# A change to a kernel

A Trainium2 kernel in raw Bass. Each change is traced through the code before it is run; then its result is given, and at the end why.

## The kernel

This version passes the check below. Parts that the changes do not touch are left out, as marked.

~~~python
from contextlib import ExitStack
import numpy as np
import concourse.bass as bass
from concourse import mybir
F32 = mybir.dt.float32
BF16 = mybir.dt.bfloat16
F16 = mybir.dt.float16
I32 = mybir.dt.int32
ALU = mybir.AluOpType
ACT = mybir.ActivationFunctionType
AX = mybir.AxisListType
P = 128
N, D = 12501, 128
E = 150000
EP = 125
EC = E // EP
R = 256
NB = -(-N // R)
NBLK = NB * R // P
FULL, LAST = N // P, N % P
BG = 7
CHUNKS = [112, 176, 256, 320, 336]
assert sum(CHUNKS) == EC and NB % BG == 0
W = 4
RING = 4
PW = 4
AHEAD = 2
ROUND = W * RING
PTURN = PW * RING
CAPS = [-(-((EP * c + NB * (P - 1)) // P) // ROUND) * ROUND for c in CHUNKS]
CMAX, CAPMAX = max(CHUNKS), max(CAPS)
TILES = sum(CAPS)
TPAD = TILES + ROUND
TILE0 = [sum(CAPS[:k]) for k in range(len(CAPS) + 1)]
COL0 = [sum(CHUNKS[:k]) for k in range(len(CHUNKS) + 1)]
K = len(CHUNKS)
MID = CAPMAX // 2
LO = 11
COLBITS = 14
QT = -(-CAPMAX // P)
B, L = 1024, 50
ST = B // P
OBW = 512
OB = -(-N // OBW)
OG = 5
SG = 4
SGS = [(l, min(SG, L - l)) for l in range(0, L, SG)]
NG = len(SGS)
GL = 10
PIECES = 7
TR = NBLK // SG
W_K, EPS = 12.0, 1e-12
assert OB == 5 * OG and NBLK % PIECES == 0 and ST % 2 == 0
def build(nc, x, out):
    ctx = ExitStack()
    with ctx:
        def sb(name, shape, dt):
            return ctx.enter_context(nc.sbuf_tensor(name, shape, dt))
        def sem(name):
            return ctx.enter_context(nc.semaphore(name))
        WORDS = 48640
        arena = sb("arena", [P, WORDS], F32)
        top = [0]
        def view(words, shape, dt, at=None, parts=P):
            start = top[0] if at is None else at
            if at is None:
                top[0] += words
            assert start + words <= WORDS, (start, words)
            v = arena[0:parts, start:start + words]
            if dt is not F32:
                v = v.bitcast(dt)
            names = " ".join("abcd"[:len(shape)])
            sizes = {"abcd"[n]: s for n, s in enumerate(shape)}
            if len(shape) > 1:
                v = v.rearrange(f"p ({names}) -> p {names}", **sizes)
            return v
        ACCW = NBLK * D
        acc = view(ACCW, [ACCW], F32)[:, 0:NBLK * D]
# ... lines 79 to 82 left out
        CPAD = CMAX + AHEAD * PW
        lo, hi, v1, v2, v3, qf, tf, t0, t1, pk = (view(CPAD, [CPAD], F32 if n < 7 else I32) for n in range(10))
# ... lines 85 to 92 left out
        ohq = view(RING * PW * P // 2, [RING, PW, P], BF16)
        ohi = view(RING * PW * 2 * P // 2, [RING, PW, 2 * P], F16)
# ... lines 95 to 98 left out
        idx_s = view(TPAD, [TPAD], I32)
        row_s = view(TPAD, [TPAD], F32)
        val_s = view(TPAD, [TPAD], F32)
        gath = view(RING * W * D, [RING, W, D], F32)
        hot = view(2 * W * R, [2, W, R], F32)
        total = view(ACCW, [ACCW], F32, at=low)
# ... lines 105 to 115 left out
        scrap = view(ST * L, [ST, L], F32)
        assert top[0] <= high
        top[0] = high
        seq_t = view(2 * SG * P, [2, SG * P], F32)
        gate = view(2 * SG * P, [2, SG * P], F32)
        turn_in = view(2 * SG * P, [2, SG, P], F32)
        square = view(D, [D], F32)
        hs = view(SG * D, [SG, D], F32)
        hs_n = view(D, [D], F32)
        hs_t = view(P, [P], F32)
        hs_w = view(P, [P], F32)
        sess = view(SG * D, [SG, D], F32)
        sess_n = view(D, [D], F32)
# ... lines 129 to 139 left out
        tab = sb("tab", [1, TPAD], I32)
# ... lines 141 to 148 left out
        row_ss, row_n = sb("row_ss", [P, NBLK], F32), sb("row_n", [P, NBLK], F32)
        ss, root, rsc = sb("ss", [P, 2], F32), sb("root", [P, 2], F32), sb("rsc", [P, 2], F32)
        iota_q = sb("iota_q", [P, P], BF16)
# ... lines 152 to 158 left out
        def bank(name):
            return ctx.enter_context(nc.psum_tensor(name, [P, 512], F32))
        ps_idx, ps_val = bank("ps_idx"), bank("ps_val")
        ps_rank = [bank("ps_rank0"), bank("ps_rank1")]
        ps_app = [ctx.enter_context(nc.psum_tensor(f"ps_app{n}", [P, W, R], F32)) for n in range(2)]
        s_rows, s_cols, s_vals = sem("rows_in"), sem("cols_in"), sem("vals_in")
        s_const = sem("constants_made")
# ... lines 166 to 182 left out
        s_hot = sem("rows_onehot")
# ... lines 184 to 186 left out
        s_clear = sem("accumulator_clear")
# ... lines 188 to 194 left out
        s_ids = sem("session_ids_in")
        s_total = sem("total_begun")
        s_feat = sem("features_in")
        s_comb = sem("combined_made")
        s_combw = sem("combined_stored")
        s_sel = sem("indices_selected")
        s_rss = sem("row_squares")
        s_rroot = sem("row_roots")
        s_scaled = sem("rows_scaled")
        s_turned = sem("rows_turned")
        s_norm = sem("rows_placed")
        s_sidx = sem("session_indices")
        s_seq = [[sem(f"seq{n}_{q}") for q in range(L // GL)] for n in range(2)]
# ... lines 208 to 214 left out
        s_used = sem("places_used")
# ... lines 216 to 237 left out
        h1 = nc.dram_tensor("h1_rows", [NBLK * P, D], F32, kind="Internal").ap()
        comb = nc.dram_tensor("combined_rows", [NBLK * P, D], F32, kind="Internal").ap()
# ... lines 240 to 245 left out
        def wait(eng, s, value):
            if not isinstance(value, int) or value > 0:
                eng.wait_ge(s, value)
        def session_steps(eng, step):
            step(0, 0, False, None)
            step(1, 1, True, None)
            with eng.Fori(0, (ST - 2) // 2) as i:
                step(2 * i + 2, 0, True, (i, 0))
                step(2 * i + 3, 1, True, (i, 1))
            step(ST, 0, True, (ST // 2 - 1, 0))
            step(ST + 1, 1, False, (ST // 2 - 1, 1))
        def score_blocks(g):
            return range(max(0, 2 * g - 2), 2 * g if g + 1 < NG else OB)
        def score_block(c, j):
            i, par = c
            n = OB * par + j
            return n % 2, OB * i + n // 2 + 1, j * OBW, min(OBW, N - j * OBW)
        def evacuate_scores(eng, mine, c, j):
            i, par = c
            b, n, at, w = score_block(c, j)
            if b != mine:
                return
            q, m = j // OG, OG * par + j // OG
            eng.wait_ge(s_sc[b], n)
            eng.wait_ge(s_rsc, 2 * i + par + 1)
            eng.wait_ge(s_free, 2 * OG * i + m + 1)
            dst = stage[:, m % 2, (j % OG) * OBW:(j % OG) * OBW + w]
            scale = rsc[:, par:par + 1]
            if mine:
                ins = eng.activation(dst, ps_score[b][:, 0:w], ACT.Copy, scale=scale)
            else:
                ins = eng.tensor_scalar(dst, ps_score[b][:, 0:w], scale, None, ALU.mult)
            ins.then_inc(s_scev[b], 1)
# ... lines 279 to 282 left out
        hot_base = [sum(phases[:n]) + 2 * n for n in range(K + 2)]
# ... lines 284 to 286 left out
        block = ctx.enter_context(nc.Block())
        def loop(eng, count, body, start=0):
            if count > start:
                with eng.Fori(start, count) as i:
                    body(i)
        def merged(eng, k, apply_turn, perm_turn):
            a = CAPS[k] // ROUND
            p = CHUNKS[k + 1] // PTURN if k + 1 < K else 0
            both = min(a, p)
            def two(i):
                for h in range(RING):
                    apply_turn(k, i, h)
                    perm_turn(k + 1, i, h)
            loop(eng, both, two)
            loop(eng, a, lambda i: [apply_turn(k, i, h) for h in range(RING)], both)
            loop(eng, p, lambda i: [perm_turn(k + 1, i, h) for h in range(RING)], both)
        @block.sync
        def _(sp):
            sp.dma_start(rows[0:EP, :], x["row"].rearrange("(p j) -> p j", p=EP)).then_inc(s_rows, 16)
            sp.dma_start(cols[0:EP, :], x["col"].rearrange("(p j) -> p j", p=EP)).then_inc(s_cols, 16)
            sp.dma_start(vals[0:EP, :], x["val"].rearrange("(p j) -> p j", p=EP)).then_inc(s_vals, 16)
            for t, src in ((w1a, x["w1"][0:P, :]), (w1b, x["w1"][P:2 * P, :]), (g1, x["g1"]), (g2, x["g2"]),
                           (pos, x["emb"][0:L, :]), (w2, x["w2"])):
                sp.dma_start(t[:], src).then_inc(s_w, 16)
            sp.dma_start(gb[:], x["gb"].rearrange("(p a) -> p a", a=1)).then_inc(s_w, 16)
            def load_table(dst, src, s):
                v = dst.rearrange("p (b d) -> p b d", d=D)
                sp.dma_start(v[:, 0:FULL, :], src[0:FULL * P, :].rearrange("(b p) d -> p b d", p=P)).then_inc(s, 16)
                sp.dma_start(v[0:LAST, FULL, :], src[FULL * P:N, :]).then_inc(s, 16)
            sp.wait_ge(s_sorted, 1)
            load_table(total, x["emb"], s_emb)
            for dst, src in ((items_i, "items"), (alias_i, "alias"), (inputs_i, "inputs")):
                sp.dma_start(dst, x[src].rearrange("(t p) l -> p t l", p=P)).then_inc(s_ids, 16)
            sp.wait_ge(s_h1, 1)
            sp.dma_start(h1.rearrange("(b p) d -> p b d", p=P),
                         acc.rearrange("p (b d) -> p b d", d=D)).then_inc(s_h1w, 16)
            sp.wait_ge(s_h1w, 16)
            sp.wait_ge(s_total, 1)
            load_table(acc, x["feat"], s_feat)
            comb_v = comb.rearrange("(b p) d -> p b d", p=P)
            for q in range(PIECES):
                w = NBLK // PIECES
                sp.wait_ge(s_comb, q + 1)
                sp.dma_start(comb_v[:, q * w:q * w + w, :],
                             acc[:, q * w * D:(q + 1) * w * D].rearrange("p (b d) -> p b d", d=D)).then_inc(s_combw, 16)
            sp.sem_inc(s_free, 2)
            def store_scores(c):
                i, par = c
                for q in range(OB // OG):
                    m = OG * par + q
                    j = q * OG + OG - 1
                    n = OB * par + j
                    sp.wait_ge(s_scev[0], OB * i + n // 2 + 2)
                    sp.sem_inc(s_staged, 1)
                    sp.wait_ge(s_scev[1], OB * i + (n + 1) // 2 + 1)
                    sp.sem_inc(s_staged, 1)
                    w = min(OG * OBW, N - q * OG * OBW)
                    sp.dma_start(out[bass.ds((2 * i + par) * P, P), q * OG * OBW:q * OG * OBW + w],
                                 stage[:, m % 2, 0:w]).then_inc(s_out[m % 2], 16)
                    sp.wait_ge(s_out[m % 2], 16 * (OG * i + m // 2 + 1))
                    sp.sem_inc(s_free, 1)
            with sp.Fori(0, ST // 2) as i:
                store_scores((i, 0))
                store_scores((i, 1))
        @block.gpsimd
        def _(pool):
            kw = dict(allow_small_or_imprecise_dtypes=True)
            pool.iota(iota_q[:], [[1, P]], base=0, channel_multiplier=0, **kw).then_inc(s_const, 1)
            pool.iota(iota_t[:], [[1, CAPMAX]], base=-MID, channel_multiplier=0, **kw).then_inc(s_const, 1)
            pool.iota(iota_r[:], [[1, R]], base=0, channel_multiplier=0, **kw).then_inc(s_const, 1)
            pool.iota(iota_tq[:], [[P, QT]], base=0, channel_multiplier=1, **kw).then_inc(s_const, 1)
            pool.memset(ones_f[:], 1.0).then_inc(s_cz, 1)
            pool.memset(zero_b[:], 0.0).then_inc(s_cz, 1)
            pool.memset(ident[:], 0.0).then_inc(s_cz, 1)
            pool.wait_ge(s_cz, 3)
            pool.affine_select(out=ident[:], in_=ident[:], compare_op=ALU.not_equal, fill=1.0,
                               base=0, pattern=[[-1, P]], channel_multiplier=1).then_inc(s_const, 1)
            pool.affine_select(out=below[:], in_=ones_f[:], compare_op=ALU.is_ge, fill=0.0,
                               base=-1, pattern=[[1, P]], channel_multiplier=-1).then_inc(s_const, 1)
            for k in range(K + 1):
                table = x["emb"] if k < K else h1
                if k == K:
                    pool.wait_ge(s_h1w, 16)
                def turn(i):
                    for h in range(RING):
                        pool.wait_ge(s_idx, idx_base[k] + i * RING + h + 1)
                        pool.sem_inc(s_cz, 1)
                        for u in range(W):
                            n = h * W + u
                            pool.indirect_dma_start(
                                out=gath[:, h, u, :], out_offset=None, in_=table[:, :],
                                in_offset=bass.IndirectOffsetOnAxis(ap=iring[:, n:n + 1], axis=0),
                            ).then_inc(s_g[h], 16)
                loop(pool, phases[k] // RING, turn)
            pool.wait_ge(s_combw, 16 * PIECES)
            with pool.Fori(0, ST // 2) as i:
                for par in range(2):
                    pool.wait_ge(s_sidx, 2 * i + par + 1)
                    pool.sem_inc(s_cz, 1)
                    for l in range(L):
                        if l % GL == 0:
                            pool.wait_ge(s_used, (2 * i + par) * (L // GL) + l // GL + 1)
                            pool.sem_inc(s_cz, 1)
                        pool.indirect_dma_start(
                            out=seq[par][:, l, :], out_offset=None, in_=comb[:, :],
                            in_offset=bass.IndirectOffsetOnAxis(ap=idx50[:, par, l:l + 1], axis=0),
                        ).then_inc(s_seq[par][l // GL], 16)
        CONSTS = 6
        @block.vector
        def _(dve):
            steps = [0]
            def link(ins):
                steps[0] = steps[0] + 1
                ins.then_inc(s_dve, 1)
                dve.wait_ge(s_dve, steps[0])
# ... lines 402 to 425 left out
            def rank(k):
                c, e = CHUNKS[k], slice(0, EP)
                oh2, seen2 = (v[e, 0:NB * c].rearrange("p (b c) -> p b c", c=c) for v in (oh, seen))
                def onehot(i):
                    for u in range(BG):
                        dve.tensor_scalar(oh2[:, bass.ds(i * BG + u, 1), :].rearrange("p a c -> p (a c)"),
                                          binb[e, 0:c], iota_r[e, bass.ds(i * BG + u, 1)], None,
                                          ALU.is_equal).then_inc(s_oh, 1)
                loop(dve, NB // BG, onehot)
                dve.wait_ge(s_oh, (k + 1) * NB)
                link(dve.tensor_tensor_scan(seen[e, 0:NB * c], ones_f[e, 0:1].to_broadcast([EP, NB * c]),
                                            oh[e, 0:NB * c], 0.0, ALU.mult, ALU.add))
                link(dve.tensor_copy(upto[e, :].unsqueeze(2), seen2[:, :, c - 1:c]))
                dve.tensor_copy(hist[e, 0:1], upto[e, 0:1])
                link(dve.tensor_tensor(hist[e, 1:NB], upto[e, 1:NB], upto[e, 0:NB - 1], ALU.subtract))
                dve.sem_inc(s_hist, 1)
                link(dve.tensor_tensor(upto[e, :], hist[e, :], upto[e, :], ALU.subtract))
                dve.wait_ge(s_cum, k + 1)
                link(dve.tensor_scalar(tiles_i[:], ps_rank[1][:, 0:NB], float(P - 1), None, ALU.add))
                link(dve.tensor_scalar(tiles_i[:], tiles_i[:], 7, None, ALU.arith_shift_right))
                link(dve.tensor_copy(tiles_f[:], tiles_i[:]))
                link(dve.tensor_tensor_scan(tiles_inc[:], ones_f[:, 0:NB], tiles_f[:], 0.0, ALU.mult, ALU.add))
                link(dve.tensor_tensor(base[:], tiles_inc[:], tiles_f[:], ALU.subtract))
                link(dve.tensor_scalar(base[:], base[:], float(P), -1.0, ALU.mult, ALU.add))
                link(dve.tensor_tensor(base[e, :], base[e, :], ps_rank[1][e, NB:2 * NB], ALU.add))
                link(dve.tensor_tensor(base[e, :], base[e, :], upto[e, :], ALU.add))
                link(dve.tensor_tensor(past[:], iota_tq[:].unsqueeze(2).to_broadcast([P, QT, NB - 1]),
                                       tiles_inc[:, 0:NB - 1].unsqueeze(1).to_broadcast([P, QT, NB - 1]),
                                       ALU.is_ge))
                link(dve.tensor_reduce(bin_of[:], past[:], AX.X, ALU.add))
                dve.tensor_scalar(bin_of[:], bin_of[:], float(R), None, ALU.mult).then_inc(s_binof, 1)
                def pick(i):
                    for u in range(BG):
                        dve.wait_ge(s_pickf, k * NB + i * BG + u + 1)
                        b = bass.ds(i * BG + u, 1)
                        dve.scalar_tensor_tensor(out=picked[e, u, 0:c],
                                                 in0=seen2[:, b, :].rearrange("p a c -> p (a c)"), scalar=base[e, b],
                                                 in1=oh2[:, b, :].rearrange("p a c -> p (a c)"),
                                                 op0=ALU.add, op1=ALU.mult).then_inc(s_pick, 1)
                loop(dve, NB // BG, pick)
                dve.wait_ge(s_row1, k + 1)
                dve.tensor_copy(tab[0:1, TILE0[k]:TILE0[k + 1]], ps_rank[1][0:1, 0:CAPS[k]])
                dve.wait_ge(s_rank, k + 1)
                link(dve.tensor_copy(pk[e, 0:c], ps_rank[0][e, 0:c]))
                link(dve.tensor_scalar(t0[e, 0:c], pk[e, 0:c], 7, None, ALU.arith_shift_right))
                link(dve.tensor_scalar(t1[e, 0:c], pk[e, 0:c], P - 1, None, ALU.bitwise_and))
                dve.tensor_scalar(tf[e, 0:c], t0[e, 0:c], float(-MID), None, ALU.add)
                link(dve.tensor_copy(qf[e, 0:c], t1[e, 0:c]))
            def make_unit(at0, n, cap):
                e = slice(0, EP)
                for u in range(PW):
                    at = bass.ds(at0 + u, 1)
                    dve.tensor_scalar(ohq[e, n, u, :], iota_q[e, :], qf[e, at], None, ALU.is_equal)
                    dve.tensor_scalar(ohi[e, n, u, 0:P], iota_q[e, :], qf[e, at], lo[e, at],
                                      ALU.is_equal, ALU.mult)
                    ins = dve.tensor_scalar(oht[e, n, u, 0:cap], iota_t[e, 0:cap], tf[e, at], None,
                                            ALU.is_equal)
                ins.then_inc(s_pd, 1)
            def start_perm(k):
                for n in range(AHEAD):
                    make_unit(n * PW, n, CAPS[k])
            def perm_turn(k, i, h):
                dve.wait_ge(s_pm, unit_base[k] + i * RING + h + 1)
                make_unit(i * PTURN + (h + AHEAD) * PW, (h + AHEAD) % RING, CAPS[k])
            def evacuate(k):
                cap, at = CAPS[k], slice(TILE0[k], TILE0[k + 1])
                dve.wait_ge(s_pz, k + 1)
                dve.wait_ge(s_pd, made_base[k + 1])
                word = arena[:, word_at:word_at + cap].bitcast(I32)
                part = arena[:, part_at:part_at + cap].bitcast(I32)
                link(dve.tensor_scalar(word, ps_idx[:, 0:cap], 64.0, None, ALU.mult))
                link(dve.tensor_scalar(idx_s[:, at], word, (1 << COLBITS) - 1, None, ALU.bitwise_and))
                link(dve.tensor_scalar(part, word, COLBITS, None, ALU.arith_shift_right))
                link(dve.tensor_copy(row_s[:, at], part))
                link(dve.tensor_copy(val_s[:, at], ps_val[:, 0:cap]))
                dve.sem_inc(s_ev, 1)
            def fill(t, h):
                dve.tensor_copy(iring[:, h * W:h * W + W], idx_s[:, bass.ds(t, W)]).then_inc(s_idx, 1)
            def make_hot(t, n, u):
                at = bass.ds(t, 1)
                return dve.tensor_scalar(hot[:, n, u, :], iota_r[:], row_s[:, at], val_s[:, at],
                                         ALU.is_equal, ALU.mult)
            def start_apply(k):
                first = TILE0[k] if k < K else 0
                if k:
                    dve.wait_ge(s_idx, idx_base[k])
                    dve.wait_ge(s_hot, hot_base[k])
                for h in range(RING):
                    fill(first + h * W, h)
                for n in range(2):
                    for u in range(W):
                        ins = make_hot(first + n * W + u, n, u)
                    ins.then_inc(s_hot, 1)
            regs = [[dve.alloc_register(f"bin_{h}_{u}") for u in range(W)] for h in range(RING)]
            def apply_turn(k, i, h):
                n = h % 2
                first = TILE0[k] if k < K else 0
                t = i * ROUND + (first + h * W)
                done = mm_base[k] * W
                dve.load(regs[h], tab[0:1, bass.ds(t, W)])
                offs = [dve.snap(r, min_val=0, max_val=(NB - 1) * R) for r in regs[h]]
                dve.wait_ge(s_mm, mm_base[k] + i * RING + h + 1)
                fill(t + ROUND, h)
                for u in range(W):
                    part = target(k)[:, bass.ds(offs[u], R)]
                    dve.wait_ge(s_acc, 1 + done + i * ROUND + h * W + u)
                    ins = dve.tensor_tensor(part, part, ps_app[n][:, u, :], ALU.add)
                    ins.then_inc(s_acc, 1)
                    last = make_hot(t + 2 * W + u, n, u)
                last.then_inc(s_hot, 1)
                dve.wait_ge(s_acc, 1 + done + i * ROUND + h * W + W)
                dve.sem_inc(s_add, 1)
            def target(k):
                return acc if k < K else total
            for v in (lo, qf, tf):
                link(dve.memset(v[0:EP, :], 0.0))
            link(dve.memset(acc, 0.0))
            link(dve.memset(idx_s, 0))
            link(dve.memset(row_s, 0.0))
            link(dve.memset(val_s, 0.0))
            link(dve.memset(tab[:], 0))
            dve.sem_inc(s_acc, 1)
            dve.sem_inc(s_add, 2)
            dve.wait_ge(s_const, CONSTS)
            prep(0)
            rank(0)
            start_perm(0)
            loop(dve, CHUNKS[0] // PTURN, lambda i: [perm_turn(0, i, h) for h in range(RING)])
            evacuate(0)
            for k in range(K):
                start_apply(k)
                if k + 1 < K:
                    prep(k + 1)
                    rank(k + 1)
                    start_perm(k + 1)
# ... lines 561 to 567 left out
            dve.wait_ge(s_emb, 32)
            dve.tensor_tensor(total, total, acc, ALU.add).then_inc(s_total, 1)
            dve.wait_ge(s_ids, 48)
            link(dve.tensor_copy(items_f, items_i))
# ... lines 572 to 582 left out
            def select(i):
                dve.wait_ge(s_sel, ST * i + 1)
                for t in range(ST):
                    dve.scalar_tensor_tensor(out=scrap[:, t, :], in0=iota_r[:, 0:L], scalar=alias_f[:, t, bass.ds(i, 1)],
                                             in1=items_f[:, t, :], op0=ALU.is_equal, op1=ALU.mult,
                                             accum_out=idx_f[:, t, bass.ds(i, 1)]).then_inc(s_sel, 1)
            loop(dve, L, lambda i: [select(i), [apply_turn(K, i, h) for h in range(RING)]])
            loop(dve, phases[K] // RING, lambda i: [apply_turn(K, i, h) for h in range(RING)], L)
            dve.wait_ge(s_sel, 1 + ST * L)
            dve.wait_ge(s_feat, 32)
            w = NBLK // PIECES * D
            for q in range(PIECES):
                at = slice(q * w, q * w + w)
                dve.scalar_tensor_tensor(out=acc[:, at], in0=total[:, at], scalar=1.0 / 3, in1=acc[:, at],
                                         op0=ALU.mult, op1=ALU.add).then_inc(s_comb, 1)
            def fill_session(t, par):
                dve.tensor_copy(idx50[:, par, :], idx_f[:, t, :] if isinstance(t, int) else
                                idx_f[:, bass.ds(t, 1), :].rearrange("p a l -> p (a l)")).then_inc(s_sidx, 1)
            fill_session(0, 0)
            dve.wait_ge(s_combw, 16 * PIECES)
            fill_session(1, 1)
            dve.wait_ge(s_rroot, 1)
            link(dve.tensor_scalar(row_n[:], row_n[:], 1.0 / 3, EPS, ALU.mult, ALU.max))
            link(dve.reciprocal(row_n[:], row_n[:]))
            link(dve.tensor_scalar(row_n[:], row_n[:], 1.0 / 3, None, ALU.mult))
            total3 = total.rearrange("p (b d) -> p b d", d=D)
            def scale_rows(first, count, n, r):
                wait(dve, s_turned, r - 1)
                dve.tensor_tensor(turn_in[:, n, 0:count, :], total3[:, bass.ds(first, count), :],
                                  row_n[:, bass.ds(first, count)].unsqueeze(2).to_broadcast([P, count, D]),
                                  ALU.mult).then_inc(s_scaled, 1)
            scale_rows(0, SG, 0, 0)
            scale_rows(SG, SG, 1, 1)
            def scale_two(i):
                for n in range(2):
                    scale_rows(i * 2 * SG + n * SG, SG, n, 2 * i + n)
# ... lines 619 to 634 left out
            def join(sums, s, before):
                dve.wait_ge(s, before + NG)
                h = SG // 2
                dve.tensor_tensor(sums[:, 0:h, :], sums[:, 0:h, :], sums[:, h:SG, :], ALU.add).then_inc(s_join, 1)
            def step(t, par, gated, c):
                first = not (isinstance(t, int) and t >= ST)
                def gather_side(g):
                    dve.wait_ge(s_tr, t * NG + g + 1)
                    add_places(hs, seq[par], lambda l: mask[:, bass.ds(t, 1), l], g, s_hsl, t * NG,
                               s_hsn, t)
                def gate_side(g):
                    l0, wl = SGS[g]
                    dve.wait_ge(s_bt, (t - 1) * NG + g + 1)
                    at = slice(l0, l0 + wl)
                    dve.tensor_tensor(beta[:, at], ps_beta[g % 2][:, at],
                                      mask[:, bass.ds(t - 1, 1), at].rearrange("p a l -> p (a l)"),
                                      ALU.mult).then_inc(s_beta, 1)
                    dve.wait_ge(s_beta, (t - 1) * NG + g + 1)
                    add_places(sess, seq[1 - par], lambda l: beta[:, l:l + 1], g, s_sel_l, (t - 1) * NG,
                               s_sess, t - 1)
                    for q in range(L // GL):
                        if l0 < (q + 1) * GL <= l0 + wl:
                            dve.wait_ge(s_sel_l, (t - 1) * NG + g + 1)
                            dve.sem_inc(s_used, 1)
                def gate_input(g):
                    l0, wl = SGS[g]
                    if g == 0:
                        dve.wait_ge(s_hwc, t)
                    dve.wait_ge(s_z, (t - 1) * NG + g + 1)
                    wait(dve, s_bt, (t - 1) * NG + g - 1)
                    dve.tensor_tensor(gate[:, ((1 - par) * NG + g) % 2, 0:wl * P].rearrange("p (l s) -> p l s", s=P),
                                      ps_hid[0][:, 0:wl * P].rearrange("p (l s) -> p l s", s=P),
                                      hs_w.unsqueeze(1).to_broadcast([P, wl, P]), ALU.add).then_inc(s_zin, 1)
# ... lines 668 to 673 left out
                    if first:
                        gather_side(g)
                    if gated and g > 1:
                        gate_side(g - 2)
                if gated:
                    gate_input(NG - 1)
                if first:
                    join(hs, s_hsl, t * NG)
                    dve.wait_ge(s_join, t + max(0, t - 1) + 1 if isinstance(t, int) else 2 * t)
                    dve.tensor_tensor(hs[:, 0, :], hs[:, 0, :], hs[:, 1, :], ALU.add).then_inc(s_hsum, 1)
                    dve.wait_ge(s_hsum, t + 1)
                    wait(dve, s_ht, t)
                    dve.tensor_scalar(hs_n, hs[:, 0, :], cinv[:, bass.ds(t, 1)], None, ALU.mult).then_inc(s_hsn, 1)
                if gated:
                    gate_side(NG - 2)
                    gate_side(NG - 1)
                    join(sess, s_sel_l, (t - 1) * NG)
                    dve.wait_ge(s_join, min(t + 1, ST) + t if isinstance(t, int) else 2 * t + 1)
                    wait(dve, s_sst, t - 1)
                    dve.tensor_tensor(sess_n, sess[:, 0, :], sess[:, 1, :], ALU.add).then_inc(s_sess, 1)
                    dve.wait_ge(s_sess, t)
                    dve.scalar_tensor_tensor(out=sess_sq, in0=sess_n, scalar=1.0, in1=sess_n, op0=ALU.mult,
                                             op1=ALU.mult, accum_out=ss[:, 1 - par:2 - par]).then_inc(s_ss, 1)
                if first and not (isinstance(t, int) and t + 2 > ST):
                    fill_session(t + 2, par)
                if gated:
                    r = rsc[:, 1 - par:2 - par]
                    dve.wait_ge(s_root, t)
                    dve.tensor_scalar(r, root[:, 1 - par:2 - par], EPS, None, ALU.max).then_inc(s_rsteps, 1)
                    dve.wait_ge(s_rsteps, 2 * t - 1)
                    dve.reciprocal(r, r).then_inc(s_rsteps, 1)
                    dve.wait_ge(s_rsteps, 2 * t)
                    dve.tensor_scalar(r, r, W_K, None, ALU.mult).then_inc(s_rsc, 1)
            dve.sem_inc(s_used, 2 * (L // GL))
            dve.sem_inc(s_scev[0], 1)
            session_steps(dve, step)
        @block.tensor
        def _(pe):
            pe.wait_ge(s_const, CONSTS)
            pe.sem_inc(s_pm, RING - AHEAD)
            pe.sem_inc(s_pickf, BG)
# ... lines 715 to 721 left out
            def rank(k):
                c, e = CHUNKS[k], slice(0, EP)
                pe.wait_ge(s_hist, k + 1)
                pe.matmul(ps_rank[1][:, 0:NB], ones_f[e, :], hist[e, :], start=True, stop=True)
                pe.matmul(ps_rank[1][:, NB:2 * NB], below[e, :], hist[e, :], start=True,
                          stop=True).then_inc(s_cum, 1)
                pe.wait_ge(s_binof, k + 1)
                for q in range(-(-CAPS[k] // P)):
                    w = min(P, CAPS[k] - q * P)
                    ins = pe.matmul(ps_rank[1][0:1, q * P:q * P + w], bin_of[:, q:q + 1], ident[:, 0:w],
                                    start=True, stop=True)
                ins.then_inc(s_row1, 1)
                dst = ps_rank[0][e, 0:c]
                pe.matmul(dst, zero_b[:, e], iota_t[:, 0:c], start=True, stop=False, skip_group_check=True)
                def add_picks(i):
                    for u in range(BG):
                        pe.wait_ge(s_pick, k * NB + i * BG + u + 1)
                        pe.matmul(dst, ident[e, e], picked[e, u, 0:c], start=False, stop=False,
                                  skip_group_check=True).then_inc(s_pickf, 1)
                loop(pe, NB // BG, add_picks)
                pe.matmul(dst, zero_b[:, e], iota_t[:, 0:c], start=False, stop=True,
                          skip_group_check=True).then_inc(s_rank, 1)
            def open_banks(k):
                if k:
                    pe.wait_ge(s_ev, k)
                for b in (ps_idx, ps_val):
                    pe.matmul(b[:, 0:CAPS[k]], zero_b[:, :], iota_t[:, 0:CAPS[k]], start=True, stop=False,
                              skip_group_check=True)
            def perm_turn(k, i, h):
                n, cap = h, CAPS[k]
                pe.wait_ge(s_pa, unit_base[k] + i * RING + h + 1)
                for u in range(PW):
                    o = oht[0:EP, n, u, 0:cap]
                    for m in range(2):
                        pe.matmul(ps_idx[:, 0:cap], ohi[0:EP, n, u, m * P:m * P + P], o,
                                  start=False, stop=False, skip_group_check=True)
                    for m in range(3):
                        ins = pe.matmul(ps_val[:, 0:cap], ohv[0:EP, n, u, m * P:m * P + P], o,
                                        start=False, stop=False, skip_group_check=True)
                ins.then_inc(s_pm, 1)
            def close_banks(k):
                for b in (ps_idx, ps_val):
                    ins = pe.matmul(b[:, 0:CAPS[k]], zero_b[:, :], iota_t[:, 0:CAPS[k]], start=False, stop=True,
                                    skip_group_check=True)
                ins.then_inc(s_pz, 1)
            def apply_turn(k, i, h):
                n = h % 2
                used = mm_base[k] // RING * 64
                pe.wait_ge(s_hot, hot_base[k] + i * RING + h + 1)
                pe.wait_ge(s_g[h], used + i * 64 + 64)
                pe.wait_ge(s_add, mm_base[k] + i * RING + h + 1)
                for u in range(W):
                    for r in range(R // P):
                        ins = pe.matmul(ps_app[n][:, u, r * P:r * P + P], hot[:, n, u, r * P:r * P + P],
                                        gath[:, h, u, :], start=True, stop=True)
                ins.then_inc(s_mm, 1)
# ... lines 778 to 789 left out
            def turn_rows(count, n, r):
                pe.wait_ge(s_scaled, r + 1)
                wait(pe, s_norm, r - 1)
                for b in range(count):
                    ins = pe.transpose(ps_turn[n][:, b * P:b * P + P], turn_in[:, n, b, :], ident[:])
                ins.then_inc(s_turned, 1)
# ... lines 796 to 800 left out
            def scores(c, j):
                i, par = c
                b, n, at, w = score_block(c, j)
                if j == 0:
                    pe.wait_ge(s_sstc, 2 * i + par + 1)
                pe.wait_ge(s_scev[b], n)
                pe.matmul(ps_score[b][:, 0:w], sess_t[:, par, :], total[:, at:at + w],
                          start=True, stop=True).then_inc(s_sc[b], 1)
            def step(t, par, gated, c):
                first = not (isinstance(t, int) and t >= ST)
                half = t // 2 if isinstance(t, int) else c[0] + 1
                def turn(g):
                    l0, wl = SGS[g]
                    n = (par * NG + g) % 2
                    wait(pe, s_seqt, t * NG + g - 1)
                    for l in range(l0, l0 + wl):
                        if l % GL == 0:
                            pe.wait_ge(s_seq[par][l // GL], (half + 1) * (16 * GL))
                        ins = pe.transpose(ps_turn[n][:, (l - l0) * P:(l - l0 + 1) * P], seq[par][:, l, :], ident[:])
                    ins.then_inc(s_tr, 1)
                def hidden(g):
                    l0, wl = SGS[g]
                    pe.wait_ge(s_seqt, t * NG + g + 1)
                    wait(pe, s_tanh, t * NG + g)
                    pe.matmul(ps_hid[1][:, 0:wl * P], w1b[:], seq_t[:, (par * NG + g) % 2, 0:wl * P],
                              start=True, stop=True).then_inc(s_m1, 1)
                def gate_input(g):
                    l0, wl = SGS[g]
                    pe.wait_ge(s_tanh, (t - 1) * NG + g + 1)
                    wait(pe, s_zin, (t - 1) * NG + g)
                    pe.matmul(ps_hid[0][:, 0:wl * P], g1_t[:], nh[:, l0 * P:(l0 + wl) * P], start=True,
                              stop=True).then_inc(s_z, 1)
                def weigh(g):
                    l0, wl = SGS[g]
                    pe.wait_ge(s_gate, (t - 1) * NG + g + 1)
                    if g >= 2:
                        pe.wait_ge(s_beta, (t - 1) * NG + g - 1)
                    n = ((1 - par) * NG + g) % 2
                    for l in range(l0, l0 + wl):
                        ins = pe.matmul(ps_beta[g % 2][:, l:l + 1], gate[:, n, (l - l0) * P:(l - l0 + 1) * P], w2[:],
                                        start=True, stop=True)
                    ins.then_inc(s_bt, 1)
                for g in range(NG):
                    if c:
                        for j in score_blocks(g):
                            scores(c, j)
                    if first:
                        turn(g)
                    if first and g:
                        hidden(g - 1)
                    if gated:
                        gate_input(g)
                    if c and g == 0:
                        pe.wait_ge(s_sess, t - 1)
                        pe.transpose(ps_sess, sess_n, ident[:]).then_inc(s_sst, 1)
                    if gated and g == 0:
                        pe.wait_ge(s_hsn, t)
                        pe.transpose(ps_mean, hs_n, ident[:]).then_inc(s_ht, 1)
                        pe.wait_ge(s_htc, t)
                        pe.matmul(ps_hw, g2_t[:], hs_t, start=True, stop=True).then_inc(s_hw, 1)
                    if gated and g > 1:
                        weigh(g - 2)
                if first:
                    hidden(NG - 1)
                if gated:
                    weigh(NG - 2)
                    weigh(NG - 1)
            session_steps(pe, step)
        @block.scalar
        def _(act):
            def perm_turn(k, i, h):
                n, e = h, slice(0, EP)
                act.wait_ge(s_pd, made_base[k] + i * RING + h + 1)
                for u in range(PW):
                    at = bass.ds(i * PTURN + h * PW + u, 1)
                    act.activation(ohi[e, n, u, P:2 * P], ohq[e, n, u, :], ACT.Copy, scale=hi[e, at])
                    for m, v in enumerate((v1, v2, v3)):
                        ins = act.activation(ohv[e, n, u, m * P:m * P + P], ohq[e, n, u, :], ACT.Copy,
                                             scale=v[e, at])
                ins.then_inc(s_pa, 1)
            act.wait_ge(s_wt, 1)
            act.activation(g1_t[:], ps_app[0][:, 0, 0:P], ACT.Copy).then_inc(s_wtc, 1)
            act.activation(g2_t[:], ps_app[0][:, 0, P:2 * P], ACT.Copy).then_inc(s_wtc, 1)
            act.activation(pos_t[:], ps_app[0][:, 1, 0:L], ACT.Copy).then_inc(s_wtc, 1)
            act.wait_ge(s_wt, 2)
            act.activation(pos_w[:], ps_app[0][:, 1, L:2 * L], ACT.Copy).then_inc(s_wtc, 1)
            for k in range(K):
                loop(act, CHUNKS[k] // PTURN, lambda i: [perm_turn(k, i, h) for h in range(RING)])
            act.wait_ge(s_comb, PIECES)
            total3 = total.rearrange("p (b d) -> p b d", d=D)
            act.sem_inc(s_rss, 1)
            def squares(i):
                act.wait_ge(s_rss, i + 1)
                act.activation(square, total3[:, bass.ds(i, 1), :].rearrange("p a d -> p (a d)"), ACT.Square,
                               accum_out=row_ss[:, bass.ds(i, 1)]).then_inc(s_rss, 1)
            loop(act, NBLK, squares)
            act.wait_ge(s_rss, NBLK + 1)
            act.activation(row_n[:], row_ss[:], ACT.Sqrt).then_inc(s_rroot, 1)
            def place(first, count, n, r):
                act.wait_ge(s_turned, r + 1)
                act.activation(total[:, bass.ds(first * P, count * P)], ps_turn[n][:, 0:count * P],
                               ACT.Copy).then_inc(s_norm, 1)
            loop(act, TR // 2, lambda i: [place(i * 2 * SG + n * SG, SG, n, 2 * i + n) for n in range(2)])
            place(TR * SG, NBLK - TR * SG, 0, TR)
            def step(t, par, gated, c):
                first = not (isinstance(t, int) and t >= ST)
                def hidden(g):
                    l0, wl = SGS[g]
                    act.wait_ge(s_m1, t * NG + g + 1)
                    for l in range(l0, l0 + wl):
                        ins = act.activation(nh[:, l * P:l * P + P], ps_hid[1][:, (l - l0) * P:(l - l0 + 1) * P],
                                             ACT.Tanh, bias=pos_w[:, L - 1 - l:L - l])
                    ins.then_inc(s_tanh, 1)
                def copy(g):
                    l0, wl = SGS[g]
                    n = (par * NG + g) % 2
                    act.wait_ge(s_tr, t * NG + g + 1)
                    wait(act, s_m1, t * NG + g - 1)
                    act.activation(seq_t[:, n, 0:wl * P], ps_turn[n][:, 0:wl * P], ACT.Copy).then_inc(s_seqt, 1)
                def gates(g):
                    l0, wl = SGS[g]
                    act.wait_ge(s_zin, (t - 1) * NG + g + 1)
                    z = gate[:, ((1 - par) * NG + g) % 2, 0:wl * P]
                    act.activation(z, z, ACT.Sigmoid, bias=gb[:]).then_inc(s_gate, 1)
                if c:
                    act.wait_ge(s_sst, t - 1)
                    act.activation(sess_t[:, par, :], ps_sess, ACT.Copy).then_inc(s_sstc, 1)
                if gated:
                    act.wait_ge(s_ht, t)
                    act.activation(hs_t, ps_mean, ACT.Copy).then_inc(s_htc, 1)
                    act.wait_ge(s_hw, t)
                    act.activation(hs_w, ps_hw, ACT.Copy).then_inc(s_hwc, 1)
                for g in range(NG):
                    if gated and g:
                        gates(g - 1)
                    if c:
                        for j in score_blocks(g):
                            evacuate_scores(act, 1, c, j)
                    if first:
                        copy(g)
                    if first and g:
                        hidden(g - 1)
                if first:
                    hidden(NG - 1)
                if gated:
                    gates(NG - 1)
                    act.wait_ge(s_ss, t)
                    act.activation(root[:, 1 - par:2 - par], ss[:, 1 - par:2 - par], ACT.Sqrt).then_inc(s_root, 1)
            act.sem_inc(s_scev[1], 1)
            session_steps(act, step)
_INS = {"items": "r_items", "inputs": "r_inputs", "alias": "r_alias_inputs", "feat": "L0_rec_item_features",
        "row": "L0_rec_adj_row", "col": "L0_rec_adj_col", "val": "L0_rec_adj_val", "emb": "L0_rec_emb",
        "w1": "L0_rec_w_1", "w2": "L0_rec_w_2", "g1": "L0_rec_glu1_w", "gb": "L0_rec_glu1_b", "g2": "L0_rec_glu2_w"}
def kernel(**inputs):
# ... lines 955 to 958 left out
    for name, full in _INS.items():
        a = np.ascontiguousarray(inputs[full])
        arrays[f"in_{name}"] = a
        x[name] = nc.dram_tensor(f"in_{name}", a.shape, mybir.dt.from_np(a.dtype), kind="ExternalInput").ap()
    out = nc.dram_tensor("scores", (B, N), F32, kind="ExternalOutput").ap()
# ... lines 964 to 967 left out
~~~

## The check

Each version is built for the chip and then run in the instruction-level simulator with its race detector on. The run must end, and the outputs must be finite and agree with the reference within bounds. A version can fail by a data race, a semaphore race, a deadlock, NaN or inf, wrong values, a read of memory that it has not written, or a refusal by the build. The simulator fills memory that was never written with NaN and refuses most reads of bytes that still belong to an earlier tile. The race detector takes semaphore waits and drains, with what follows from them, as order. Queue order serves between TensorE's matmuls and transposes, except in the row-tile case below; on another engine it does not order a compute instruction's write after an earlier compute instruction's read, whatever the distance. It also counts as data races, when nothing orders them, two engines on one PSUM bank and 32-partition quadrant, reads included; two matmuls from different row tiles of one tiling mode into one bank and quadrant; and two Pool instructions in which different Q7 cores both read or both write the same 16 partitions, the cores being counted from each operand's start partition. A wait on an engine's compute instruction covers its earlier compute instructions. Most reads of SBUF or PSUM bytes last written under another tensor's name are refused, padding included.

## Change 1, to the kernel above

~~~diff
--- before.py
+++ after.py
@@ -49,8 +49,11 @@
 GL = 10
 PIECES = 7
 TR = NBLK // SG
+RB = 7
+RA = 8 * RB
 W_K, EPS = 12.0, 1e-12
-assert OB == 5 * OG and NBLK % PIECES == 0 and ST % 2 == 0
+assert (NBLK - RA) % RB == 0
+assert OB <= 2 * NG and OB == 5 * OG and NBLK % PIECES == 0 and ST % 2 == 0
 def build(nc, x, out):
     ctx = ExitStack()
     with ctx:
@@ -119,7 +122,7 @@
         seq_t = view(2 * SG * P, [2, SG * P], F32)
         gate = view(2 * SG * P, [2, SG * P], F32)
         turn_in = view(2 * SG * P, [2, SG, P], F32)
-        square = view(D, [D], F32)
+        square = view(2 * RB * D, [2, RB, D], F32)
         hs = view(SG * D, [SG, D], F32)
         hs_n = view(D, [D], F32)
         hs_t = view(P, [P], F32)
@@ -198,7 +201,7 @@
         s_comb = sem("combined_made")
         s_combw = sem("combined_stored")
         s_sel = sem("indices_selected")
-        s_rss = sem("row_squares")
+        s_rss = [sem("row_squares_scalar"), sem("row_squares_vector")]
         s_rroot = sem("row_roots")
         s_scaled = sem("rows_scaled")
         s_turned = sem("rows_turned")
@@ -255,7 +258,7 @@
             step(ST, 0, True, (ST // 2 - 1, 0))
             step(ST + 1, 1, False, (ST // 2 - 1, 1))
         def score_blocks(g):
-            return range(max(0, 2 * g - 2), 2 * g if g + 1 < NG else OB)
+            return range(max(0, 2 * g - 2), min(2 * g, OB))
         def score_block(c, j):
             i, par = c
             n = OB * par + j
@@ -363,6 +366,11 @@
                                base=0, pattern=[[-1, P]], channel_multiplier=1).then_inc(s_const, 1)
             pool.affine_select(out=below[:], in_=ones_f[:], compare_op=ALU.is_ge, fill=0.0,
                                base=-1, pattern=[[1, P]], channel_multiplier=-1).then_inc(s_const, 1)
+            for v in (lo, hi, qf, tf):
+                pool.memset(v[0:EP, :], 0.0).then_inc(s_const, 1)
+            pool.memset(tab[:], 0).then_inc(s_const, 1)
+            for v in (idx_s, row_s, val_s, acc):
+                pool.memset(v, 0.0 if v is not idx_s else 0).then_inc(s_clear, 1)
             for k in range(K + 1):
                 table = x["emb"] if k < K else h1
                 if k == K:
@@ -391,7 +399,7 @@
                             out=seq[par][:, l, :], out_offset=None, in_=comb[:, :],
                             in_offset=bass.IndirectOffsetOnAxis(ap=idx50[:, par, l:l + 1], axis=0),
                         ).then_inc(s_seq[par][l // GL], 16)
-        CONSTS = 6
+        CONSTS, CLEARED = 11, 4
         @block.vector
         def _(dve):
             steps = [0]
@@ -471,22 +479,25 @@
                 link(dve.tensor_scalar(t1[e, 0:c], pk[e, 0:c], P - 1, None, ALU.bitwise_and))
                 dve.tensor_scalar(tf[e, 0:c], t0[e, 0:c], float(-MID), None, ALU.add)
                 link(dve.tensor_copy(qf[e, 0:c], t1[e, 0:c]))
-            def make_unit(at0, n, cap):
+            def make_unit(at0, n, cap, alone):
                 e = slice(0, EP)
                 for u in range(PW):
                     at = bass.ds(at0 + u, 1)
                     dve.tensor_scalar(ohq[e, n, u, :], iota_q[e, :], qf[e, at], None, ALU.is_equal)
                     dve.tensor_scalar(ohi[e, n, u, 0:P], iota_q[e, :], qf[e, at], lo[e, at],
                                       ALU.is_equal, ALU.mult)
+                    if alone:
+                        dve.tensor_scalar(ohi[e, n, u, P:2 * P], iota_q[e, :], qf[e, at], hi[e, at],
+                                          ALU.is_equal, ALU.mult)
                     ins = dve.tensor_scalar(oht[e, n, u, 0:cap], iota_t[e, 0:cap], tf[e, at], None,
                                             ALU.is_equal)
                 ins.then_inc(s_pd, 1)
             def start_perm(k):
                 for n in range(AHEAD):
-                    make_unit(n * PW, n, CAPS[k])
+                    make_unit(n * PW, n, CAPS[k], k == 0)
             def perm_turn(k, i, h):
                 dve.wait_ge(s_pm, unit_base[k] + i * RING + h + 1)
-                make_unit(i * PTURN + (h + AHEAD) * PW, (h + AHEAD) % RING, CAPS[k])
+                make_unit(i * PTURN + (h + AHEAD) * PW, (h + AHEAD) % RING, CAPS[k], k == 0)
             def evacuate(k):
                 cap, at = CAPS[k], slice(TILE0[k], TILE0[k + 1])
                 dve.wait_ge(s_pz, k + 1)
@@ -537,13 +548,6 @@
                 dve.sem_inc(s_add, 1)
             def target(k):
                 return acc if k < K else total
-            for v in (lo, qf, tf):
-                link(dve.memset(v[0:EP, :], 0.0))
-            link(dve.memset(acc, 0.0))
-            link(dve.memset(idx_s, 0))
-            link(dve.memset(row_s, 0.0))
-            link(dve.memset(val_s, 0.0))
-            link(dve.memset(tab[:], 0))
             dve.sem_inc(s_acc, 1)
             dve.sem_inc(s_add, 2)
             dve.wait_ge(s_const, CONSTS)
@@ -551,6 +555,7 @@
             rank(0)
             start_perm(0)
             loop(dve, CHUNKS[0] // PTURN, lambda i: [perm_turn(0, i, h) for h in range(RING)])
+            dve.wait_ge(s_clear, CLEARED)
             evacuate(0)
             for k in range(K):
                 start_apply(k)
@@ -599,13 +604,23 @@
                 dve.tensor_copy(idx50[:, par, :], idx_f[:, t, :] if isinstance(t, int) else
                                 idx_f[:, bass.ds(t, 1), :].rearrange("p a l -> p (a l)")).then_inc(s_sidx, 1)
             fill_session(0, 0)
+            total3 = total.rearrange("p (b d) -> p b d", d=D)
+            dve.sem_inc(s_rss[1], RB)
+            def squares(i):
+                dve.wait_ge(s_rss[1], RB * i + RB)
+                for u in range(RB):
+                    b = bass.ds(i * RB + (RA + u), 1)
+                    row = total3[:, b, :].rearrange("p a d -> p (a d)")
+                    dve.scalar_tensor_tensor(out=square[:, 1, u, :], in0=row, scalar=1.0, in1=row, op0=ALU.mult,
+                                             op1=ALU.mult, accum_out=row_ss[:, b]).then_inc(s_rss[1], 1)
+            loop(dve, (NBLK - RA) // RB, squares)
             dve.wait_ge(s_combw, 16 * PIECES)
             fill_session(1, 1)
+            dve.sem_inc(s_used, 2 * (L // GL))
             dve.wait_ge(s_rroot, 1)
             link(dve.tensor_scalar(row_n[:], row_n[:], 1.0 / 3, EPS, ALU.mult, ALU.max))
             link(dve.reciprocal(row_n[:], row_n[:]))
             link(dve.tensor_scalar(row_n[:], row_n[:], 1.0 / 3, None, ALU.mult))
-            total3 = total.rearrange("p (b d) -> p b d", d=D)
             def scale_rows(first, count, n, r):
                 wait(dve, s_turned, r - 1)
                 dve.tensor_tensor(turn_in[:, n, 0:count, :], total3[:, bass.ds(first, count), :],
@@ -677,6 +692,9 @@
                         gate_side(g - 2)
                 if gated:
                     gate_input(NG - 1)
+                if c:
+                    for j in score_blocks(NG):
+                        evacuate_scores(dve, 0, c, j)
                 if first:
                     join(hs, s_hsl, t * NG)
                     dve.wait_ge(s_join, t + max(0, t - 1) + 1 if isinstance(t, int) else 2 * t)
@@ -704,7 +722,6 @@
                     dve.reciprocal(r, r).then_inc(s_rsteps, 1)
                     dve.wait_ge(s_rsteps, 2 * t)
                     dve.tensor_scalar(r, r, W_K, None, ALU.mult).then_inc(s_rsc, 1)
-            dve.sem_inc(s_used, 2 * (L // GL))
             dve.sem_inc(s_scev[0], 1)
             session_steps(dve, step)
         @block.tensor
@@ -860,6 +877,9 @@
                         pe.matmul(ps_hw, g2_t[:], hs_t, start=True, stop=True).then_inc(s_hw, 1)
                     if gated and g > 1:
                         weigh(g - 2)
+                if c:
+                    for j in score_blocks(NG):
+                        scores(c, j)
                 if first:
                     hidden(NG - 1)
                 if gated:
@@ -873,7 +893,8 @@
                 act.wait_ge(s_pd, made_base[k] + i * RING + h + 1)
                 for u in range(PW):
                     at = bass.ds(i * PTURN + h * PW + u, 1)
-                    act.activation(ohi[e, n, u, P:2 * P], ohq[e, n, u, :], ACT.Copy, scale=hi[e, at])
+                    if k:
+                        act.activation(ohi[e, n, u, P:2 * P], ohq[e, n, u, :], ACT.Copy, scale=hi[e, at])
                     for m, v in enumerate((v1, v2, v3)):
                         ins = act.activation(ohv[e, n, u, m * P:m * P + P], ohq[e, n, u, :], ACT.Copy,
                                              scale=v[e, at])
@@ -888,13 +909,16 @@
                 loop(act, CHUNKS[k] // PTURN, lambda i: [perm_turn(k, i, h) for h in range(RING)])
             act.wait_ge(s_comb, PIECES)
             total3 = total.rearrange("p (b d) -> p b d", d=D)
-            act.sem_inc(s_rss, 1)
+            act.sem_inc(s_rss[0], RB)
             def squares(i):
-                act.wait_ge(s_rss, i + 1)
-                act.activation(square, total3[:, bass.ds(i, 1), :].rearrange("p a d -> p (a d)"), ACT.Square,
-                               accum_out=row_ss[:, bass.ds(i, 1)]).then_inc(s_rss, 1)
-            loop(act, NBLK, squares)
-            act.wait_ge(s_rss, NBLK + 1)
+                act.wait_ge(s_rss[0], RB * i + RB)
+                for u in range(RB):
+                    b = bass.ds(i * RB + u, 1)
+                    act.activation(square[:, 0, u, :], total3[:, b, :].rearrange("p a d -> p (a d)"), ACT.Square,
+                                   accum_out=row_ss[:, b]).then_inc(s_rss[0], 1)
+            loop(act, RA // RB, squares)
+            act.wait_ge(s_rss[0], RB + RA)
+            act.wait_ge(s_rss[1], RB + NBLK - RA)
             act.activation(row_n[:], row_ss[:], ACT.Sqrt).then_inc(s_rroot, 1)
             def place(first, count, n, r):
                 act.wait_ge(s_turned, r + 1)
@@ -940,10 +964,14 @@
                         copy(g)
                     if first and g:
                         hidden(g - 1)
+                if gated:
+                    gates(NG - 1)
+                if c:
+                    for j in score_blocks(NG):
+                        evacuate_scores(act, 1, c, j)
                 if first:
                     hidden(NG - 1)
                 if gated:
-                    gates(NG - 1)
                     act.wait_ge(s_ss, t)
                     act.activation(root[:, 1 - par:2 - par], ss[:, 1 - par:2 - par], ACT.Sqrt).then_inc(s_root, 1)
             act.sem_inc(s_scev[1], 1)
~~~

### Trace

1. Hunks in order.
 - RB = 7, RA = 56 and two asserts are new.
 - `square` grows from [128] to [2, 7, 128] F32, so later arena views move by 1664 words.
 - `s_rss` becomes two semaphores.
 - `score_blocks` loses its tail. PE, DVE and ACT each handle `score_blocks(NG)` after their g loop.
 - Pool memsets lo, hi, qf, tf and tab (s_const), and idx_s, row_s, val_s and acc (s_clear). The DVE memsets go, CONSTS = 11, CLEARED = 4.
 - For k = 0, DVE makes the upper half of `ohi` and ACT skips it.
 - DVE squares rows 56..97 before its `s_combw` wait. ACT squares rows 0..55.
 - The `s_used` preload moves up.
 - ACT `gates(NG - 1)` moves ahead of the last evacuation and `hidden(NG - 1)`.

2. Constants. NB = 49, NBLK = 98, NG = 13, OB = 25. (98 - 56) % 7 = 0 and 25 <= 26, so both asserts hold. `score_blocks(0)` is empty, g=1 gives 0..1, g=12 gives 22..23 and g=13 gives block 24. Each block is covered once.

3. Does s_const reach 11? Four iotas, two affine_selects, four [EP] memsets and one tab memset make 11. All come from Pool, and DVE and PE wait for the full sum. Every new Pool operand is in SBUF starting at partition 0, so Q7 cores keep to their own partitions.

4. Is a cleared buffer touched too early? tab, lo, hi, qf and tf are touched by DVE only after `dve.wait_ge(s_const, CONSTS)`. idx_s, row_s and val_s are first written in `evacuate(0)`, and acc is first read in apply 0. Both come after `dve.wait_ge(s_clear, CLEARED)`, which needs all four increments. prep and rank scratch must be disjoint from these buffers, because rank(k+1) runs while they are live. The prep body is left out. Closed.

5. `hi` in make_unit, k = 0. Columns reach 112 + 8 = 120. prep fills up to 112, and the Pool memset supplies the rest. Many `link` waits in rank(0) stand between prep and this read, so DVE reads finished data. Could prep(1) overwrite hi under a pending DVE read? `dve.wait_ge(s_pd, made_base[k + 1])` in evacuate(0) closes it.

6. `ohi` upper half. PE waits s_pa, ACT's increment follows its s_pd wait, and s_pd covers the earlier DVE writes, so PE sees them. Reuse of a slot: turn h makes unit h+2 after s_pm >= h+1 with a preload of 2, hence after PE finished unit h-2. At k = 1, ACT writes the half after s_pd of the new unit, which follows s_pz of k = 0. Ordered.

7. Tail of the scores. For par 0, n = 24 gives bank 0 (DVE). For par 1, n = 49 gives bank 1 (ACT).
 - PE waits for block 22's evacuation, done inside g=12. DVE reaches block 24 after gate_input(12), which needs only PE's gate_input(12).
 - ACT's gates(12) waits for that s_zin. PE's score 24 does not depend on gates(12).
 - ACT's hidden(12) needs PE hidden(12), which needs s_tanh of group 11, issued in ACT's loop.
 - s_free for m = 4 needs group 2 stored, blocks 10..14.

 No cycle. Part of step is left out.

8. Moved `s_used`. Pool still waits `s_combw` at 16 * PIECES before any session gather, and DVE gives the 20 after its own combw wait. Later increments come from the same engine. No new exposure.

9. Square counts. DVE preloads 7; i=0 waits 7, i=1 waits 14, i=5 waits 42, and the final value is 49. ACT preloads 7, makes 8 trips and ends at 63. The Sqrt waits for 63 and 49, matching `RB + RA` and `RB + NBLK - RA`. The row_ss columns are disjoint: 0..55 and 56..97. A slot of square is rewritten only after the previous trip's seven have completed. `total` is complete, since the last apply_turn waits on s_acc. Values are right.

10. What does DVE's new write to `square[:, 1, ...]` land on? Before, ACT alone wrote square, behind `act.wait_ge(s_comb, PIECES)`, which covers every earlier DVE instruction. DVE's first post-high write in this section was scale_rows, behind the combw wait. The new DVE squares come before that wait. At i=0 their only wait is s_rss[1] >= 7, met by the bare `sem_inc`, so it covers no earlier DVE instruction.

11. Which DVE instruction is still uncovered there? In the last apply_turn(K), the closing wait is on s_acc, raised by the add at u=3. `make_hot(t + 2 * W + u, n, u)` for u=3 is issued after that add. It increments s_hot, and DVE does not wait on that again. The s_sel wait belongs to selects issued before this. The s_feat wait concerns a DMA started by s_total. The seven s_comb instructions are not waited on by DVE before the squares.

12. Do the bytes meet? CAPS are 160, 224, 304, 368, 384, sum 1440, and TPAD = 1456. The final turn has t = 89 * 16 + 12 = 1436, so the last make_hot reads row_s and val_s at column 1447. scrap, below `high`, is used while idx_s..hot are live. The views after `top[0] = high` appear meant to reuse the buffers dead after apply K. The definition of high is left out. If idx_s starts at high, offsets are: idx_s 0, row_s 1456, val_s 2912..4368, gath 4368. seq_t, gate and turn_in take 3072 words, so square is 3072..4864 and its DVE half 3968..4864. val_s[1447] is offset 4359, inside `square[:, 1, 3, :]` (4352..4480).

13. Could high lie after hot instead, leaving the regions disjoint? acc is 12544 words and idx_s..hot 8464. oh and seen hold 49 * 336 elements each, about 16464 words together in 2 bytes, and there are further buffers besides. The post-high group needs at least 6400 words. Placed in sequence these press past 48640, so reuse is the likelier layout. The exact sum cannot be formed, for space as well.

14. Does queue order save the pair? The write of trip 0, u=3 follows a DVE read of the same word. By the check's rule, queue order on VectorE does not order a write after an earlier read at any distance. The seven comb operations and fill_session between them therefore do not help. gath readers are safe, since PE's s_mm was waited for.

15. Weighing. Clears, ohi, score tail and counts all close. The weak point is the DVE squares ahead of the `s_combw` wait, overwriting val_s bytes that the last make_hot reads as its scalar, with no wait covering it. It rests on the hidden value of `high`, but the size argument favours it. The forecast is a report of a data race on the arena between two DVE instructions; values would still be right.

Verdict before the run: it fails with a data race (chance of passing: 39 in 100).

### Result

The version failed with a data race.

~~~text
RaceCondition: Single-core race (core 0)
WRITE(arena) without proper synchronization with prior op READ(arena) which is DVE instruction #11498, but this WRITE is only synchronized with DVE instructions through #11497.
Prior Instruction I-9274 : DVE TensorScalarPtr out=[dt.float32@arena_set+48196:[[48640, 128], [1, 256]]] in=[dt.float32@iota_r_set:[[256, 128], [1, 256]], dt.float32@arena_set:R[DVE_tmp_9279][[48640, 128], [1, 1]], dt.float32@arena_set:R[DVE_tmp_9285][[48640, 128], [1, 1]]] op0=AluOpType.is_equal reverse0=False op1=AluOpType.mult reverse1=False apply_transpose=False is_tensor_scalar_addr=False is_scalar_tensor_tensor=False is_tensor_tensor_scan=False negate_second_output=False  update:S[rows_onehot]++1
Current Instruction I-9365 : DVE TensorScalarPtr out=[dt.float32@arena_set+44340:[[48640, 128], [1, 128]], dt.float32@row_ss_set:R[DVE_tmp_9363][[98, 128], [1, 1]]] in=[dt.float32@arena_set:R[DVE_tmp_9372][[48640, 128], [1, 128]], 1, dt.float32@arena_set:R[DVE_tmp_9372][[48640, 128], [1, 128]]] op0=AluOpType.mult reverse0=False op1=AluOpType.mult reverse1=False apply_transpose=False is_tensor_scalar_addr=False is_scalar_tensor_tensor=True is_tensor_tensor_scan=False negate_second_output=False  update:S[row_squares_vector]++1
~~~

## Trying a fix

Step 11 names the pair and step 12 the bytes: I-9274 is that uncovered `make_hot`, DVE #11498, writing hot at 48196. I-9365 is the square at 44340, step 12's slot. Coverage stops at #11497, so a wait on the later `s_comb` increments closes it.

~~~diff
--- before.py
+++ after.py
@@ -606,4 +606,5 @@
             fill_session(0, 0)
             total3 = total.rearrange("p (b d) -> p b d", d=D)
+            dve.wait_ge(s_comb, PIECES)
             dve.sem_inc(s_rss[1], RB)
             def squares(i):
~~~

The seventh `s_comb` increment comes from a DVE instruction after the last `make_hot`, and a wait covers its engine's earlier ones, so every square follows that read. All seven increments are already issued, so the wait cannot deadlock and no count changes. Gath readers are covered by `s_mm`. What remains is a fault this one hid: the session gathers released sooner by the moved `s_used`, or the score tail, partly left out. Passing is likely. Chance of passing: 85 in 100.

The patched version passed the check.

The run confirms that a covering wait before the first square closes the race, and the rest of the change passes with it; it was not run on a chip. The patch cures the fault for the check. It adds a little more order than the pair needs: the squares also wait for the seven comb instructions, though both only read `total`. The change stays whole.

## Why change 1 failed

The check's rule decides: queue order on VectorE does not order a write after an earlier read, and a wait covers only what stands before the awaited increment.

In the passing kernel ACT wrote `square` behind `act.wait_ge(s_comb, PIECES)`, and DVE's `turn_in` writes stood behind the s_combw wait. Both cover the last make_hot.

A chip is unlikely to be harmed (not run): seven large comb instructions lie between on a queue that the Trainium skill's PSUM page calls strict FIFO.

On a chip. Only the checker objects to this; by the code and the pages no harm to the result on a chip follows (not run).

The trace in hindsight. The forecast was right, by the real cause. Steps 10 to 12 decided it.

Step 7 is false in "needs only PE's gate_input(12)". DVE's gate_input(12) also waits s_bt for (t - 1) * NG + 11, that is PE's weigh(10), which PE issues before score 24, so no cycle follows.

Step 8 is false in "gives the 20": `dve.sem_inc(s_used, 2 * (L // GL))` adds 2 * 5 = 10. The ordering that it argues is unaffected.

Step 12 assumed that idx_s starts at `high`, and step 13 argued for reuse from sizes partly unprinted. The message settles the overlap: counted back from the `hot` slice, idx_s starts at 39988, and 39988 + 4352 is the blamed address. The patched version's pass settles the build and space doubts, and the score tail in the simulator.

To carry over. When work writing a reused arena view moves ahead of a wait, find the last instruction on each engine, the writing engine included, that touches the old view, and check that a wait or drain ahead of the new write covers it: a wait on an increment raised just before that instruction does not.
